# A change to a kernel

A Trainium2 kernel in raw Bass. Each change is traced through the code before it is run; then its result is given, and at the end why.

## The inputs

From the reference program:

~~~python
kernel_name = 'mk_gnn_ffn_d1_gnn_r8_3ebd99'
~~~

The reference program's inputs, by name, type and shape:

~~~text
x: float32 [6250, 256]
src: int32 [206250]
dst: int32 [206250]
edge_weight: float32 [206250]
L0_gnn_W6: float32 [256, 256]
L0_gnn_b6: float32 [256]
L0_gnn_W7: float32 [256, 256]
L0_gnn_b7: float32 [256]
L0_gnn_Wp: float32 [256, 256]
L0_gnn_bp: float32 [256]
L0_ffn_gamma: float32 [256]
L0_ffn_beta: float32 [256]
L0_ffn_Wr: float32 [256, 8]
L0_ffn_br: float32 [8]
L0_ffn_W1: float32 [8, 256, 512]
L0_ffn_b1: float32 [8, 512]
L0_ffn_W2: float32 [8, 512, 256]
L0_ffn_b2: float32 [8, 256]
~~~

## The kernel

This version passes the check below. Parts that the changes do not touch are left out, as marked.

~~~python
from contextlib import ExitStack
import concourse.bass as bass
from concourse import mybir
F32 = mybir.dt.float32
BF16 = mybir.dt.bfloat16
I32 = mybir.dt.int32
U32 = mybir.dt.uint32
ALU = mybir.AluOpType
ACT = mybir.ActivationFunctionType
AX_X = mybir.AxisListType.X
RMAX = bass.bass_isa.ReduceOp.max
P = 128
TG = 8
TS = 1
TI = 2
TQ = 2
WIN = 32
GROWS = 64
GPI = 8
RING = 4
OH_RING = 3
X_LOADS = 5
STATS_FROM = 3
PT = 2
ACT_TILES = 2
NEWTON = 3
RSQRT_MAGIC = 0x5F3759DF
CHUNKS = 24
CT = 30
DT = CHUNKS * CT
TW = 7
LOOP_GROUPS = 96
STEP_FROM = 3
GROUP_AT = [7 * s + 2 for s in range(GPI)]
COMBINE_AFTER = 3
EARLY_PAIRS, LOOP_PAIRS, TAIL_FROM = 9, 22, 4
MERGED_PAIRS = 10, 11
PAIR_SLOTS, PAIR_EVERY = 4, 3
CAP = 6400
# ... lines 40 to 46 stand in the diff
def ceil_div(a, b):
    return -(-a // b)
class Links:
    def __init__(self, eng, sem):
        self.eng, self.sem, self.base, self.n = eng, sem, 0, 0
    def at(self, base):
        self.base, self.n = base, 0
        return self
    def __call__(self, ins, wait=None):
        self.n += 1
        ins.then_inc(self.sem, 1)
        if wait:
            wait(self.eng, self.sem, self.base + self.n)
        else:
            self.eng.wait_ge(self.sem, self.base + self.n)
def gnn_moe_kernel(nc, A):
    x, src, dst, ew = A["x"], A["src"], A["dst"], A["edge_weight"]
    out = A["out"]
    N, D = A["n_nodes"], x.shape[1]
    E8 = src.shape[1]
    NG = A["n_groups"]
    NE = A["n_experts"]
    H = A["hidden"]
    KD = D // P
    HC = H // P
    NIT = E8 // (TG * GPI)
    FULL, REM = NG // GPI, NG % GPI
    NPAIR = ceil_div(N, PT * P)
    NB = NPAIR * PT
    XB_ALL = ceil_div(N, P)
    NPASS = ceil_div(N, WIN)
    GALL = E8 // TG
    NQ = E8 // TQ
    ROW = D + 1
    LAST = N - (NPAIR - 1) * PT * P
    AWID = P + TW
    KEYS = XB_ALL * TW
    MID = KEYS // 2
    G0 = DT // TG
    L1_GROUPS = NG - G0
    TAIL = L1_GROUPS - LOOP_GROUPS
    ZROWS = NB * P + P
    assert KD == 2 and D == 256 and NE == 8 and HC == 4
    assert NPAIR == FULL and NIT == FULL + 1 and 0 < LAST <= P
    assert N + P <= CAP and (2 * N + NE * (P - 1)) // P == BLOCKS
    assert DT % TG == 0 and XB_ALL == NB - 1 and TAIL > 0 and LOOP_GROUPS * 2 == CHUNKS * GPI
    XB = NB // X_LOADS
    with ExitStack() as ctx:
        def sb(name, shape, dt=F32):
            return ctx.enter_context(nc.sbuf_tensor(name, shape, dt))
        def sem(name):
            return ctx.enter_context(nc.semaphore(name))
        def sems(name, n):
            return [sem(f"{name}{i}") for i in range(n)]
        table = [nc.dram_tensor(f"table{i}", (XB_ALL * P, ROW), F32, kind="Internal").ap() for i in range(2)]
        zsum = [nc.dram_tensor(f"zsum{i}", (ZROWS, ROW), F32, kind="Internal").ap() for i in range(2)]
        rows_of = nc.dram_tensor("rows_of", (GALL * P, TG * ROW), F32, kind="Internal").ap()
        chunks = nc.dram_tensor("chunks", (CHUNKS * P, XB_ALL * AWID), F32, kind="Internal").ap()
        FILL, TRASH = NE * CAP, NE * CAP + P
        sorted_x = nc.dram_tensor("sorted_x", (TRASH + PT * P, PAY), F32, kind="Internal").ap()
        acc = nc.dram_tensor("acc", (NB * P, D), F32, kind="Internal").ap()
        w_sb = sb("w_sb", [P, E8])
        rel = sb("rel", [P, E8])
        src_i = sb("src_i", [P, E8], I32)
        s_all = sb("s_all", [P, RING * TG * WIN])
        s_mat = s_all[:, :].rearrange("p (r t w) -> p r t w", r=RING, t=TG)
        zs = sb("zs", [P, ROW])
        zc = sb("zc", [GROWS, 2, ROW])
        zcd = sb("zcd", [P, 2, ROW])
        zk = sb("zk", [P, ROW])
        ccol = sb("ccol", [P, GALL])
        csel = sb("csel", [P, GALL])
        cseld = sb("cseld", [P, CHUNKS])
        bg_i = sb("bg_i", [P, GALL], I32)
        bc_i = sb("bc_i", [P, CHUNKS], I32)
        off_i = sb("off_i", [P, DT], I32)
        w7 = sb("w7", [P, KD, D])
        cols = sb("cols", [P, 4 * KD + NE * HC])
        b6c, b7c, gac, bec = (cols[:, KD * i:KD * (i + 1)] for i in range(4))
        b1c = cols[:, 4 * KD:]
# ... lines 127 to 337 left out
        z_in = [sems(f"z_in{L}_", 2) for L in range(2)]
# ... lines 339 to 345 left out
        b2_mm, acc_ready, acc_stored, place_links, placed, mask_links = (
            sem(n) for n in ("b2_mm", "acc_ready", "acc_stored", "place_links", "placed", "mask_links"))
        sent = sem("sent")
# ... lines 349 to 369 left out
        def bc_mid(ap, n):
            return ap.unsqueeze(1).broadcast_to([P, n, ap.shape[-1]])
        def bc_in(ap, n):
            return ap.unsqueeze(2).broadcast_to([P, ap.shape[-1], n])
        def tiles(ap, it, s):
            return ap[:, bass.ds(it * (GPI * TG) + s * TG, TG)]
        def pair_rows(t, b):
            return t[bass.ds(b * (PT * P), PT * P), :].rearrange("(t p) n -> p t n", p=P)
        PAIRS_FROM = STATS_FROM + X_LOADS
        ONES = 2 * (FULL - PAIRS_FROM) - NPAIR
        NORM_SLOT, XT_SLOT, PRODUCT_SLOT, FEAT_SLOT = (0, 3), (3, 6), (2, 5), (5, 7)
        assert 0 <= ONES
        def degree_iterations(eng, f, between=None):
            with eng.Fori(0, STATS_FROM) as it:
                f(it, None, [])
            with eng.Fori(STATS_FROM, PAIRS_FROM) as it:
                f(it, it - STATS_FROM, [])
            if between:
                between()
            with eng.Fori(PAIRS_FROM, PAIRS_FROM + ONES) as it:
                f(it, None, [it - PAIRS_FROM])
            def twos(it):
                first = it * 2 - (2 * PAIRS_FROM + ONES)
                f(it, None, [first, first + 1])
            with eng.Fori(PAIRS_FROM + ONES, FULL - 1) as it:
                twos(it)
            twos(FULL - 1)
        def wait_apart(eng, sem_, value):
            if not isinstance(value, int):
                eng.compute_val(value)
            eng.wait_ge(iota_made, 3)
            eng.wait_ge(sem_, value)
        def flag(eng):
            eng.wait_ge(setup_done, SETUP_DONE)
            return eng.value_load(bad_i[0:1, 0:1], min_val=0, max_val=1)
        def chunk_slot(it, u):
            return 2 * it - 1 + u // CT, u % CT - STEP_FROM
        STEPS = CT - 4
        ZERO_BEHIND = (8, 16, 23, STEPS - 1)
        SLICES = len(ZERO_BEHIND)
        def first_of_step(step):
            return XB_ALL * step // STEPS
        def slice_bounds(i):
            return first_of_step(ZERO_BEHIND[i - 1] + 1) if i else 0, first_of_step(ZERO_BEHIND[i] + 1)
        LATE_PAIR = LOOP_PAIRS + 1
        TURNS = TAIL - TAIL_FROM
        TAIL_PAIRS = [range(0)] * TAIL_FROM + [range(LATE_PAIR * k // TURNS, LATE_PAIR * (k + 1) // TURNS)
                                               for k in range(TURNS)]
        LAST_STEPS = [STEPS * k // TAIL_FROM for k in range(TAIL_FROM + 1)] + [STEPS] * TURNS
        def all_passes(eng, L, f, before, between, after):
            with eng.Fori(0, NPASS) as w:
                before(w)
                with eng.Fori(0, GALL) as g:
                    f[0](g, w * GALL + g + L * NPASS * GALL)
                between(w)
                with eng.Fori(0, GALL) as g:
                    f[1](g, w * GALL + g + L * NPASS * GALL)
                after(w)
        def tiles_of(ap, g):
            return ap[:, bass.ds(g * TG, TG)]
        DENSE_PAIRS, GROUP_PAIRS = range(MERGED_PAIRS[0]), range(MERGED_PAIRS[-1] + 1, NPAIR)
        def tiles_before(row):
            return ceil_div(row * NG * TG, N)
        def chunks_for(b):
            return ceil_div(tiles_before((b + 1) * PT * P) + CT // 2, CT)
        def groups_for(b):
            return min(ceil_div(tiles_before((b + 1) * PT * P) + 2 * TG - DT, TG), L1_GROUPS)
        SLOT_STEPS = [STEPS * j // 4 for j in range(5)]
        def pair_from(b):
            if b in DENSE_PAIRS:
                return 4 * chunks_for(b) + 1
            return 4 * CHUNKS + 2 if b in MERGED_PAIRS else groups_for(b)
        def pair_starts():
            slot, starts = 0, []
            for b in sorted(range(NPAIR), key=lambda b: (pair_from(b), b)):
                slot = max(slot, pair_from(b))
                starts.append((slot, b))
                slot += PAIR_EVERY
            return starts
        STARTS = pair_starts()
# ... lines 450 to 455 stand in the diff
                f(n, c if c < CHUNKS else None, j, n if n < L1_GROUPS else None, STAGES_AT[n])
        def blocks_of(b):
            return 1 if isinstance(b, int) and b == NPAIR - 1 else PT
        @block.sync
        def _(sp):
            sp.dma_start(src_i[:, :], src).then_inc(src_in, 16)
            sp.dma_start(w_sb[:, :], ew).then_inc(w_in, 16)
            for i in range(X_LOADS):
                rows = x[i * XB * P:(i + 1) * XB * P, :].rearrange("(t p) n -> p t n", p=P)
                sp.wait_ge(dve_setup, 1)
                sp.dma_start(x_all[:, i * XB:(i + 1) * XB], rows).then_inc(x_in, 16)
            for t, a in ((w6, A["W6"]), (w7[:], A["W7"])):
                sp.dma_start(t, a.rearrange("(k p) n -> p k n", p=P)).then_inc(consts_in, 16)
            for t, a in ((b6c, A["b6"]), (b7c, A["b7"]), (gac, A["gamma"]), (bec, A["beta"]), (b1c, A["b1"])):
                sp.dma_start(t, a).then_inc(consts_in, 16)
            zero_rows = zrow[:, 0, 0, :]
            def zero_fill(L, first):
                sp.dma_start(zsum[L][first, :], zero_rows).then_inc(z_stored[L], 16)
            sp.wait_ge(zero_made, 1)
            for L in range(2):
                for i in range(TAIL_FILLS):
                    zero_fill(L, slice(ZROWS - (i + 1) * P, ZROWS - i * P))
            end, bulk = E8 - 1, P - 16
            again = ([(dst_l, dst)],
                     [(prev_l[1:bulk + 1, :], dst[0:bulk, :]), (prev_l[bulk + 1:P, :], dst[bulk:P - 1, :]),
                      (prev_l[0:1, 1:], dst[P - 1:P, 0:end])],
                     [(next_l[0:bulk, :], dst[1:bulk + 1, :]), (next_l[bulk:P - 1, :], dst[bulk + 1:P, :]),
                      (next_l[P - 1:P, 0:end], dst[0:1, 1:]), (next_l[P - 1:P, end:], dst[P - 1:P, end:])],
                     [(ewn_l[0:bulk, :], ew[1:bulk + 1, :]), (ewn_l[bulk:P - 1, :], ew[bulk + 1:P, :]),
                      (ewn_l[P - 1:P, 0:end], ew[0:1, 1:]), (ewn_l[P - 1:P, end:], ew[P - 1:P, end:])],
                     [(tmin_l, dst[0:1, :].broadcast_to([P, E8]))],
                     [(tmax_l, dst[P - 1:P, :].broadcast_to([P, E8]))])
            for i, loads in enumerate(again):
                sp.wait_ge(f_norm, ceil_div((i + 1) * E8, PT * D))
                for t, a in loads:
                    sp.dma_start(t, a).then_inc(late_in, 16)
            for i in range(TABLE0_PARTS):
                first, last = i * XB, min((i + 1) * XB, XB_ALL)
                sp.wait_ge(xp_scaled, i + 1)
                sp.dma_start(table[0][first * P:last * P, :].rearrange("(h p) n -> p h n", p=P),
                             xp[:, first:last]).then_inc(table_in[0], 16)
            def store_group(L, n):
                m = L * L1_GROUPS + n
                base = sp.value_load(bg_i[0:1, G0 + n:G0 + n + 1], min_val=0, max_val=ZROWS - GROWS)
                sp.wait_ge(zc_ready, m + 1)
                sp.wait_ge(z_stored[L], n * 16 + 16 * ZERO_FILLS[L])
                sp.dma_start(zsum[L][bass.ds(base, GROWS), :], zc[:, m % 2]).then_inc(z_stored[L], 16)
            def chunk_base(c):
                return sp.value_load(bc_i[0:1, c:c + 1], min_val=0, max_val=ZROWS - 2 * P)
            def store_rows(L, c):
                base = chunk_base(c)
                sp.wait_ge(zcd_ready[L], c + 1)
                if c:
                    sp.wait_ge(zd_stored[L], 16 * c)
                sp.dma_start(zsum[L][bass.ds(base, P), :], zcd[:, c % 2]).then_inc(zd_stored[L], 16)
            def store_chunk(c):
                sp.wait_ge(added, CT * (c + 1))
                sp.dma_start(chunks[c * P:(c + 1) * P, :], adj[:, c % 2].rearrange("p h w -> p (h w)")
                             ).then_inc(chunk_stored, 16)
            def load_chunk(c):
                sp.wait_ge(applied[1], SLICES * (c - 1))
                sp.dma_start(adj[:, c % 2].rearrange("p h w -> p (h w)"), chunks[c * P:(c + 1) * P, :]
                             ).then_inc(chunk_in[c % 2], 16)
            def load_pair(L, b, slot, turn, made):
                if made is not None:
                    sp.wait_ge(zr_made[L], made)
                sp.dma_start(zrow[:, slot], pair_rows(zsum[L], b)).then_inc(z_in[L][slot], 16)
            def load_early(b):
                if b == EARLY_PAIRS:
                    sp.wait_ge(zd_stored[0], 16 * CHUNKS)
                if b >= LOOP_PAIRS:
                    sp.wait_ge(z_stored[0], 16 * (ZERO_FILLS[0] + groups_for(b)))
                load_pair(0, b, b % 2, b // 2, b - 1 if b > 1 else None)
            def store_table(b):
                sp.wait_ge(p_out, b + 1)
                if isinstance(b, int) and b == NPAIR - 1:
                    sp.dma_start(table[1][b * PT * P:, :], xp[:, XB_ALL - 1]).then_inc(p_stored, 16)
                else:
                    sp.dma_start(pair_rows(table[1], b), xp[:, bass.ds(b * PT, PT)]).then_inc(p_stored, 16)
            def load_l2_consts():
# ... lines 536 to 602 left out
                    if g is not None:
                        store_group(1, g)
                    if n == 4 * CHUNKS - 1:
                        merge_rows(1)
                        store_rows(1, CHUNKS - 1)
                    for i, b, s in stages:
                        if s == PAIR_SLOTS - 1:
                            store_acc(i, b)
                layer2_slots(layer2_slot)
            with sp.Else():
                for L in range(2):
                    if L == 0:
                        sp.wait_ge(table_in[0], 16 * TABLE0_PARTS)
                    else:
                        sp.wait_ge(p_stored, 16 * NPAIR)
                    sp.wait_ge(z_stored[L], 16 * TAIL_FILLS)
                    sp.dma_start(table[L][:, D:ROW].rearrange("(b p) a -> p (b a)", p=P), do_col[:, 0:XB_ALL],
                                 allow_slow_non_contiguous=True).then_inc(do_in_table, 16)
                    with sp.Fori(0, GALL) as g:
                        wait_apart(sp, rows_stored, (g + L * GALL) * 16)
                        sp.dma_start(idx, tiles_of(src, g)).then_inc(idx_in, 16)
                        wait_apart(sp, e_gathered, (g + L * GALL) * (16 * TG) + 16 * TG)
                        sp.dma_start(rows_of[bass.ds(g * P, P), :], gat[:, 0].rearrange("p t n -> p (t n)")
                                     ).then_inc(rows_stored, 16)
                    sp.wait_ge(rows_stored, 16 * GALL * (L + 1))
                    with sp.Fori(0, NPASS) as w:
                        with sp.Fori(0, GALL) as g:
                            wait_apart(sp, e_mm, w * GALL + g + L * NPASS * GALL)
                            sp.dma_start(gat[:, 0].rearrange("p t n -> p (t n)"), rows_of[bass.ds(g * P, P), :]
                                         ).then_inc(e_in, 16)
                        sp.wait_ge(pass_out, w + L * NPASS + 1)
                        sp.dma_start(zsum[L][bass.ds(w * WIN, WIN), :], zk[0:WIN, :]).then_inc(pass_stored, 16)
                    sp.wait_ge(pass_stored, 16 * NPASS * (L + 1))
                    if L == 0:
                        with sp.Fori(0, NPAIR - 1) as b:
                            load_pair(0, b, 0, b, b)
                            store_table(b)
                        load_pair(0, NPAIR - 1, 0, NPAIR - 1, NPAIR - 1)
                        store_table(NPAIR - 1)
                load_l2_consts()
                with sp.Fori(0, NPAIR) as b:
                    load_pair(1, b, 0, b, b)
                    load_x(b, b)
                    store_acc(b, b)
            sp.wait_ge(sent, 16 * 2 * PT * NPAIR)
            sp.wait_ge(pay0_made, 1)
            sp.dma_start(sorted_x[FILL:FILL + P, :], pay0[:, :]).then_inc(filled, 16)
            sp.wait_ge(counted, 1)
            for e in range(NE):
                end = sp.value_load(fill_i[0:1, e:e + 1], min_val=0, max_val=FILL)
                sp.dma_start(sorted_x[bass.ds(end, P), :], pay0[:, :]).then_inc(filled, 16)
            sp.wait_ge(filled, 16 * (1 + NE))
            for j in range(BLOCKS):
                first = sp.value_load(first_i[0:1, j:j + 1], min_val=0, max_val=FILL)
                if j >= XB_RING:
                    sp.wait_ge(xe_T, j - XB_RING + 1)
                    sp.wait_ge(cols_made, j - XB_RING + 1)
                sp.dma_start(xe[:, j % XB_RING], sorted_x[bass.ds(first, P), :]).then_inc(xe_in[j % XB_RING], 16)
            sp.wait_ge(y_added, 16 * BLOCKS)
            whole = N // PARTS_OUT * PARTS_OUT
            sp.dma_start(out[0:whole, :].rearrange("(a r) n -> a (r n)", a=PARTS_OUT),
                         acc[0:whole, :].rearrange("(a r) n -> a (r n)", a=PARTS_OUT)).then_inc(out_stored, 16)
            sp.dma_start(out[whole:N, :], acc[whole:N, :]).then_inc(out_stored, 16)
            sp.wait_ge(out_stored, 32)
        @block.gpsimd
        def _(pool):
            pool.iota(iota_i, pattern=[[1, P]], base=0, channel_multiplier=0).then_inc(iota_made, 1)
            pool.iota(row_i, pattern=[[0, 1]], base=0, channel_multiplier=1).then_inc(iota_made, 1)
            pool.iota(tok_i[:, :], pattern=[[P, NB]], base=0, channel_multiplier=1).then_inc(iota_made, 1)
            pool.iota(key_i, pattern=[[1, KEYS]], base=-MID, channel_multiplier=0).then_inc(iota_made, 1)
            pool.wait_ge(bad_made, 1)
            pool.partition_all_reduce(bad_all[:, :], bad_f[:, 7:8], P, RMAX).then_inc(bad_shared, 1)
            def gathers(L, n):
                m = L * L1_GROUPS + n
                r = m % RING
                if m >= RING:
                    pool.wait_ge(seg_done, m - RING + 1)
                for j in range(TG):
                    col = (G0 + n) * TG + j
                    pool.indirect_dma_start(gat[:, r, j, :], None, table[L],
                                            bass.IndirectOffsetOnAxis(ap=src_i[:, col:col + 1], axis=0)
# ... lines 684 to 690 stand in the diff
            with pool.If(bad < 1):
                pool.wait_ge(src_in, 16)
                pool.wait_ge(table_in[0], 16 * TABLE0_PARTS)
                for n in range(L1_GROUPS):
                    gathers(0, n)
                pool.wait_ge(p_stored, 16 * NPAIR)
# ... lines 697 to 704 stand in the diff
                    pool.wait_ge(src_in, 16)
                    def one(g):
                        wait_apart(pool, idx_in, (g + L * GALL) * 16 + 16)
                        for j in range(TG):
                            pool.indirect_dma_start(gat[:, 0, j, :], None, table[L],
                                                    bass.IndirectOffsetOnAxis(ap=idx[:, j:j + 1], axis=0)
                                                    ).then_inc(e_gathered, 16)
                    with pool.Fori(0, GALL) as g:
                        one(g)
                with pool.Fori(0, NPAIR) as b:
                    for q in range(2 * PT):
                        send(b, 0, q)
            pool.wait_ge(acc_stored, 16 * NPAIR)
            for j in range(BLOCKS):
                pool.wait_ge(y_ready, j + 1)
                if j:
                    pool.wait_ge(y_added, 16 * j)
                pool.indirect_dma_start(acc, bass.IndirectOffsetOnAxis(ap=row_e[:, j % XB_RING], axis=0),
                                        ye[:, j % 2], None, compute_op=ALU.add).then_inc(y_added, 16)
        @block.vector
        def _(dve):
            step = Links(dve, dve_setup)
            dve.memset(zrow[:, 0, 0, :], 0.0).then_inc(zero_made, 1)
            dve.memset(zc[:], 0.0)
            dve.memset(zcd[:], 0.0)
            dve.memset(eps[:, :], 1e-12)
            dve.memset(zero[:, :], 0.0)
            dve.memset(pay0[:, :], 0.0)
            dve.memset(ones_b[:, :], 1.0)
            dve.memset(bad_f[:, :], 0.0)
            dve.wait_ge(iota_made, 4)
            dve.tensor_copy(iota_f[:, :], iota_i)
            dve.tensor_copy(iota_b[:, :], iota_i)
            dve.tensor_copy(iota_key[:, 0:KEYS], key_i)
            step(dve.tensor_copy(row_f[:, :], row_i))
            dve.tensor_copy(tok[:, :], tok_i[:, :])
            dve.tensor_scalar(next_of[:, :], iota_f[:, 0:NE], float(CAP), None, ALU.mult)
            dve.tensor_scalar(first_of[:, :], iota_f[:, 0:NE], float(CAP), None, ALU.mult)
            dve.tensor_scalar(tri[:, :], iota_f[:, :], row_f[:, 0:1], None, ALU.is_gt)
            dve.tensor_scalar(pay0[:, PAY - 1:PAY], row_f[:, :], float(N), None, ALU.add).then_inc(pay0_made, 1)
            step(dve.tensor_scalar(ident[:, :], iota_f[:, :], row_f[:, 0:1], None, ALU.is_equal))
            dve.tensor_copy(iota_rep, bc_in(iota_f[:, :], TI))
            dve.wait_ge(src_in, 16)
            step(dve.tensor_single_scalar(src_hi_i, src_i[:, :], 7, op=ALU.logical_shift_right))
            step(dve.tensor_single_scalar(src_lo_i, src_i[:, :], P - 1, op=ALU.bitwise_and))
            step(dve.tensor_copy(src_hi, src_hi_i))
            dve.tensor_copy(src_lo, src_lo_i).then_inc(src_made, 1)
            dve.tensor_copy(src_lo_f, src_lo_i).then_inc(src_made, 1)
            for i in range(2):
                dve.wait_ge(part_made, i + 1)
                dve.tensor_tensor(rest[i], w_sb[:, :] if i == 0 else rest[0], w3[:, i, :],
                                  ALU.subtract).then_inc(rest_made, 1)
                dve.wait_ge(rest_made, i + 1)
            dve.wait_ge(part_made, 3)
            dve.wait_ge(src_made, 2)
            dve.memset(xp[:, :, D:ROW], 1.0)
            def rsqrt_of(link, var):
                v, y, a, b = (rv[:, i, 0:var.shape[-1]] for i in range(4))
                half = rvi[:, 0:var.shape[-1]]
                link(dve.tensor_scalar(v, var, 1e-5, None, ALU.add))
                link(dve.tensor_single_scalar(half, v.bitcast(I32), 1, op=ALU.logical_shift_right))
                link(dve.tensor_scalar(y.bitcast(I32), half, -1.0, float(RSQRT_MAGIC), ALU.mult, ALU.add))
                for _ in range(NEWTON):
                    link(dve.tensor_tensor(a, y, y, ALU.mult))
                    link(dve.tensor_tensor(b, a, v, ALU.mult))
                    link(dve.tensor_scalar(a, b, -0.5, 1.5, ALU.mult, ALU.add))
                    link(dve.tensor_tensor(y, a, y, ALU.mult))
                return y
            NORM_STEPS = 2 + 3 + 4 * NEWTON
            def norm_of(link, given):
                for t in range(PT):
                    last = dve.bn_stats(st6[:, t, :], given[:, t, :])
                link(last, wait_apart)
                for t in range(PT):
                    last = dve.bn_aggr(mv[:, t, :], st6[:, t, :])
                link(last)
                return rsqrt_of(link, mv[:, 0:PT, 1])
            def normalize(to, given, y):
                for t in range(PT):
                    last = dve.tensor_scalar(to[:, t, :], given[:, t, :], mv[:, t, 0:1], y[:, t:t + 1], ALU.subtract,
# ... lines 785 to 823 left out
            def degree_iteration(it, load, pairs):
                for s in range(GPI):
# ... lines 826 to 828 left out
                    for i, b in enumerate(pairs):
# ... lines 830 to 936 left out
            def tile_offsets(t):
                _, values = nc.values_load_multi_w_load_instructions(
# ... lines 939 to 964 left out
            def scale_pair(L, b, i, slot, turn, free, roots):
                dve.wait_ge(z_in[L][slot], turn * 16 + 16)
                here = rs_in[:, bass.ds(b * PT, PT)]
                if roots:
                    dve.tensor_scalar(din2[:, 0, :], zrow[:, slot, :, D], 2.0 ** -20, None, ALU.max).then_inc(din_made, 1)
# ... lines 970 to 974 left out
                for t in range(PT):
                    last = dve.tensor_scalar(zr[:, slot, t], zrow[:, slot, t, 0:D], rs_in[:, bass.ds(b * PT + t, 1)],
# ... lines 977 to 980 left out
            def residual_and_norms(i, slot, sent_pairs):
                ln.at(i * LN_STEPS)
                dve.wait_ge(proj_mm, i + 1)
                if not isinstance(i, int) or i:
# ... lines 985 to 992 left out
                if sent_pairs is not None:
                    wait_apart(dve, sent, sent_pairs * (16 * 2 * PT))
                normalize(zx[:, slot, :, 0:D], xs, y).then_inc(z_ready, 1)
# ... lines 996 to 999 left out
            def router(i, b, slot):
# ... lines 1001 to 1013 left out
                if isinstance(b, int) and b == NPAIR - 1:
# ... lines 1015 to 1021 left out
                dve.tensor_copy(zx[:, slot, :, PAY - 1], tok[:, bass.ds(b * PT, PT)])
                route(dve.tensor_tensor(zx[:, slot, :, D:D + NE], wsel[:, :, 0, :], wsel[:, :, 1, :], ALU.add))
# ... lines 1024 to 1036 left out
            def places(i, b, slot):
# ... lines 1038 to 1043 left out
                if isinstance(b, int) and b == NPAIR - 1:
                    place(dve.tensor_tensor(idx_f, idx_f, trash.unsqueeze(2).broadcast_to([P, PT, 2]), ALU.add))
                dve.tensor_copy(idx_i[:, slot], idx_f).then_inc(placed, 1)
# ... lines 1047 to 1049 left out
            def pair_stage(i, b, s, slot, turn, sent_pairs):
                if s == 0:
                    scale_pair(1, b, i, slot, turn, i, False)
                if s == 1:
                    residual_and_norms(i, slot, sent_pairs)
                if s == 2:
                    router(i, b, slot)
                if s == 3:
                    places(i, b, slot)
# ... lines 1059 to 1105 left out
            def experts():
# ... lines 1107 to 1109 left out
                for j in range(BLOCKS):
                    if j % LOADED == 0:
                        _, of = nc.values_load_multi_w_load_instructions(
# ... lines 1113 to 1214 left out
        def _(act):
# ... lines 1216 to 1308 left out
            def layer2_slot(n, c, j, g, stages):
# ... lines 1310 to 1315 left out
                for i, _, s in stages:
# ... lines 1317 to 1319 left out
                for i, _, s in stages:
# ... lines 1321 to 1366 left out
            def degree_iteration(it, load, pairs):
                for s in range(GPI):
                    act_one_hots(it, s)
                    for i, b in enumerate(pairs):
# ... lines 1371 to 1447 left out
        def _(pe):
# ... lines 1449 to 1510 left out
            def pair_T(L, b, slot):
                pe.wait_ge(zr_made[L], b + 1)
                pe.wait_ge(h_ready[L], b)
                for t in range(PT):
                    for k in range(KD):
                        last = pe.transpose(ps_T[:, k, t * P:(t + 1) * P], zr[:, slot, t, k * P:(k + 1) * P],
# ... lines 1517 to 1533 left out
            def normed_T(i, slot):
                pe.wait_ge(z_ready, i + 1)
                for t in range(PT):
                    for k in range(KD):
                        last = pe.transpose(ps_zT[:, k, t * P:(t + 1) * P], zx[:, slot, t, k * P:(k + 1) * P],
                                            ident[:, :])
                last.then_inc(zT_mm, 1)
            def logits(i):
                pe.wait_ge(zT_ready, i + 1)
                pe.wait_ge(wT_ready, i)
                pe.wait_ge(placed, i)
# ... lines 1545 to 1549 left out
            def ranks(i, slot):
# ... lines 1551 to 1557 left out
                for t in range(PT):
                    last = pe.transpose(ps_wT[:, t], zx[:, slot, t, D:D + NE], ident[:, :])
# ... lines 1560 to 1566 left out
            def stage_first(i, slot, s):
                if s == 0:
                    pair_T(1, i, slot)
                if s == 2:
                    normed_T(i, slot)
                if s == 3:
                    ranks(i, slot)
# ... lines 1574 to 1580 left out
            def layer2_slot(n, c, j, g, stages):
# ... lines 1582 to 1588 left out
                for i, _, s in stages[:1]:
# ... lines 1590 to 1594 left out
                for i, _, s in stages[:1]:
                    stage_last(i, s)
                for i, _, s in stages[1:]:
# ... lines 1598 to 1629 left out
            def degree_iteration(it, load, pairs):
                for s in range(GPI):
                    out_degrees(it, s)
                    for i, b in enumerate(pairs):
# ... lines 1634 to 1715 left out
def kernel(**inputs):
# ... lines 1717 to 1722 left out
    ne, _, h = a["L0_ffn_W1"].shape
# ... lines 1724 to 1751 left out
    aps.update(n_nodes=n, n_groups=n_groups, n_experts=ne, hidden=h)
# ... lines 1753 to 1755 left out
~~~

## The check

Each version is built for the chip and then run in the instruction-level simulator with its race detector on. The run must end, and the outputs must be finite and agree with the reference within bounds. A version can fail by a data race, a semaphore race, a deadlock, NaN or inf, wrong values, a read of memory that it has not written, or a refusal by the build. The simulator fills memory that was never written with NaN and refuses most reads of bytes that still belong to an earlier tile.

## Change 1, to the kernel above

~~~diff
--- before.py
+++ after.py
@@ -40,7 +40,7 @@
 PAY = 265
 XB_RING = 3
 BLOCKS = 105
-SEND_LAG = 7
+SEND_LAG = 5
 PARTS_OUT = 16
 TINY_EW = 2.0 ** -15
 HUGE_EW = 2.0 ** 40
@@ -450,6 +450,8 @@
         SLOTS = STARTS[-1][0] + PAIR_SLOTS
         STAGES_AT = [[(i, b, n - slot) for i, (slot, b) in enumerate(STARTS) if 0 <= n - slot < PAIR_SLOTS]
                      for n in range(SLOTS)]
+        SENDS_AT = [[(i, n - slot - SEND_LAG) for i, (slot, b) in enumerate(STARTS) if n - slot - SEND_LAG in (0, 1)]
+                    for n in range(SLOTS + SEND_LAG)]
         def layer2_slots(f):
             for n in range(SLOTS):
                 c, j = n // 4, n % 4
@@ -684,7 +686,8 @@
                                             ).then_inc(gathered[r], 16)
             def send(i, slot, q):
                 wait_apart(pool, placed, i + 1)
-                wait_apart(pool, sent, (i * (2 * PT) + q) * 16)
+                if q == 0 or not isinstance(i, int) or i == NPAIR - 1:
+                    wait_apart(pool, sent, (i * (2 * PT) + q) * 16)
                 pool.indirect_dma_start(sorted_x, bass.IndirectOffsetOnAxis(
                     ap=idx_i[:, slot, q // 2, q % 2:q % 2 + 1], axis=0), zx[:, slot, q // 2, :], None).then_inc(sent, 16)
             bad = flag(pool)
@@ -697,8 +700,9 @@
                 for n in range(SLOTS + SEND_LAG):
                     if n < L1_GROUPS:
                         gathers(1, n)
-                    for i, _, q in STAGES_AT[n - SEND_LAG] if n >= SEND_LAG else []:
-                        send(i, i % 2, q)
+                    for i, half in SENDS_AT[n]:
+                        for q in range(half * PT, half * PT + PT):
+                            send(i, i % 2, q)
             with pool.Else():
                 for L in range(2):
                     pool.wait_ge(do_in_table, 16 * (L + 1))
~~~

### Trace

1. The diff, hunk by hunk.
   - `SEND_LAG` goes from 7 to 5.
   - `SENDS_AT` is new: for each slot n it lists (pair index i, half) with half = n - start - 5 in (0, 1). Its length is `SLOTS + SEND_LAG`.
   - `send` keeps its `placed` wait. Its `sent` wait now runs only for q == 0, a non-int i, or i == NPAIR-1. It touches `sorted_x`, `idx_i`, `zx`, `sent`.
   - The pool loop now issues q = 0,1 at start+5 and q = 2,3 at start+6, where it issued one q per slot at start+7 to start+10.

2. Sizes. `BLOCKS` = 105 gives 2N+1016 in 13440..13567, so N is 6212..6275. `XB_ALL == NB - 1` and N+P <= 6400 cap it at 6272. NPAIR = 25, NB = 50, FULL = 25, NG = 200..207, G0 = 90, L1_GROUPS = 110..117.

3. Are all sends issued once? For pair start S, n = S+5 gives q 0,1 and n = S+6 gives q 2,3. The last start is SLOTS-4, so its halves fall at SLOTS+1 and SLOTS+2, inside the SLOTS+5 entries. Total 25*4*16 = 1600, which equals `16 * 2 * PT * NPAIR` on sp.

4. Can a `sent` wait pass on the wrong increments? At i = 0 the four DMAs start from 0 and end at 64. Pair 1's q = 0 waits for 64. The Trainium skill, in its DMA page, warns that DMAs in flight sharing one semaphore make intermediate values ambiguous. Here nothing of pair 1 is issued before 64, so 64 needs all four full counts. At i = 12 the boundary is 768, with the same argument. At i = 24 each q waits for 1536, 1552, 1568, 1584, with one DMA in flight. DVE's wait, `sent_pairs * (16 * 2 * PT)`, is also a multiple of 64, hence exact.

5. Do the sends now in flight together write the same rows of `sorted_x`? Queue order would not help: the DMA page orders nothing between two such writes. Experts are `CAP` = 6400 rows apart (`next_of` multiplies by CAP), and N + P <= CAP keeps expert ranges separate. A token's two choices go to two experts and each token takes its own rank; the rank arithmetic is left out. Under that layout the 512 rows of an ordinary pair are distinct.

6. Padding rows are the exception. `if isinstance(b, int) and b == NPAIR - 1` adds `trash.unsqueeze(2).broadcast_to([P, PT, 2])`, the same addition for both choices, and `sorted_x` holds only PT*P trash rows, so q = 0 and q = 1 may hit the same ones. The serial exemption tests i, not b. Is i = 24 the pair b = 24? Dense pairs start from at most 97, merged from 98, and `groups_for(24)` = L1_GROUPS >= 110, with ties sorted by b. So b = 24 sorts last, and i == NPAIR-1 serialises exactly that pair. In the Else branch i is not an int, so every send waits.

7. Would a checker treating an indirect write as the whole of `sorted_x` object? The printed lines do not settle that. The nearest line is the fill loop, `sorted_x[bass.ds(end, P), :]`, eight runtime-addressed stores without waits between them; those are direct DMAs, so the doubt stays as risk.

8. Sources. `placed` >= i+1 comes from the copy into `idx_i[:, slot]`, still waited by each q, so the earlier lag is not what orders these reads. `zx` values are written earlier on DVE in stages 1 and 2. Slot reuse: `normalize` into `zx` follows the `sent` wait; the exact `sent_pairs` argument is left out and unchanged, and it counts whole pairs.

9. Does the shorter lag block Pool in a cycle? At n = S+5 `gathers(1, n)` is issued first, then Pool waits for `placed`, which DVE produces at slot S+3. Gathers through S+5 are already queued; the last needs `seg_done` of group S+1. Starts are at least 3 apart, so pair i-2 was sent by S(i-2)+6 <= S(i), before Pool can block on pair i. DVE's stage-1 wait on pair i-2 is therefore met. No pair after i reaches stage 1 by S+3. The ring wait is looser than before: the last send of a pair sits at S+6, not S+10.

10. Operands are the same legal indirect DMAs; no memory grows.

11. Forecast: a pass. The riskiest new access is four scatters into `sorted_x` unordered among themselves. Distinct expert rows close it, with `i == NPAIR - 1` closing the trash rows. The remaining risk is a data race reported on indirect writes.

Verdict before the run: it passes the check (chance of passing: 75 in 100).

### Result

The version passed the check. It also gave the right result on a Trainium2 chip.

## Why change 1 passed

A near version failed with a data race:

~~~text
RaceCondition: Single-core race (core 0)
WRITE(sorted_x) without proper synchronization with prior op WRITE(sorted_x) that updates sent to 1552, but this WRITE only waited on sent >= 1536. Both are SDMA packets (numbered per (queue, engine) ring, over the whole run, in the order their producers registered them): prior is packet #1888 on SWDGE queue 0 (qPoolDynamic) engine 10; current is packet #1889 on SWDGE queue 0 (qPoolDynamic) engine 10: same ring (engine 10), but no packet from #1888 up to (not including) #1889 carries DMB or WB, and a bit on the later packet itself orders nothing before it. Remedy: DMB or WB on the earlier pack [cut]
[cut]
~~~

From that version to this one:

~~~diff
--- before.py
+++ after.py
@@ -686,7 +686,7 @@
                                             ).then_inc(gathered[r], 16)
             def send(i, slot, q):
-                if q == 0:
-                    wait_apart(pool, placed, i + 1)
-                    wait_apart(pool, sent, i * (2 * PT * 16))
+                wait_apart(pool, placed, i + 1)
+                if q == 0 or not isinstance(i, int) or i == NPAIR - 1:
+                    wait_apart(pool, sent, (i * (2 * PT) + q) * 16)
                 pool.indirect_dma_start(sorted_x, bass.IndirectOffsetOnAxis(
                     ap=idx_i[:, slot, q // 2, q % 2:q % 2 + 1], axis=0), zx[:, slot, q // 2, :], None).then_inc(sent, 16)
~~~

The change lets the four scatters of an ordinary pair into `sorted_x` run together. The place most likely to break is the last pair. There `trash.unsqueeze(2).broadcast_to([P, PT, 2])` adds the same offset to both choices, so padding tokens' two sends can name the same trash rows.

The line that holds is `if q == 0 or not isinstance(i, int) or i == NPAIR - 1:`, followed by a wait for `(i * (2 * PT) + q) * 16`. At i = 24 the waits are 1536, 1552, 1568 and 1584, so one send finishes before the next starts.

The near version waited only under `if q == 0:`. Its message names exactly that pair: a write that takes `sent` to 1552, and a next write that had waited only for 1536 = 24·64. These are q = 0 and q = 1 of pair 24. No earlier pair is named, which fits distinct rows there (likely; the rank lines are left out).

The rule is in the message and in the DMA skill page: two DMAs on one engine or queue are not ordered in their writes, and the page gives the full completion count as the order that a kernel's author has (the message also names a barrier bit, DMB or WB, on the earlier packet). The near version also waited for `placed` only at q = 0; the message does not concern that.

The trace in hindsight. The forecast was right. Step 6 decided it: pair 24 sorts last, so the exemption by i covers the trash rows, and its four waits in step 4 recount correctly. 

Step 5 rested on left-out rank arithmetic, and step 8 on the left-out `sent_pairs` argument. The pass settles, for the checker, step 7's doubt: ordinary pairs' overlapping scatters are not reported as whole-tensor writes. The near message confirms that step 6's collision is real to the checker when the waits are missing.

To carry over. When scatters into one DRAM tensor are let run together, check each group of indices for rows named twice, padding rows above all, and check that the groups which repeat a row still wait for the full completion count of the DMA before.
